# Last attention block of each batch: normalisation and output projection split into 128-column quarters

A Trainium2 kernel in raw Bass, reviewed for correctness before it was run.

## The reference

~~~python
import numpy as np
import jax
import jax.numpy as jnp
def _softmax(x, axis=-1):
    return jax.nn.softmax(x, axis=axis)
def _gelu(x):
    return jax.nn.gelu(x, approximate=True)
def _silu(x):
    return jax.nn.silu(x)
def _sigmoid(x):
    return jax.nn.sigmoid(x)
def _layernorm(x, axis=-1, eps=1e-05):
    m = jnp.mean(x, axis=axis, keepdims=True)
    v = jnp.var(x, axis=axis, keepdims=True)
    return (x - m) / jnp.sqrt(v + eps)
def _scatter_add(tgt, idx, src, axis=0):
    return tgt.at[idx].add(src)
def _segment_sum(src, seg, n):
    return jax.ops.segment_sum(src, seg, n)
kernel_name = 'mk_seq_preln_d1_jaxref_r4_0d9228'
def setup_inputs(seed: int=0):
    np.random.seed(seed)
    _w = jnp.asarray
    def _L0_attn_setup():
        import jax, jax.numpy as jnp
        import numpy as np
        BASE_FREQUENCY = 10000.0
        LRP = 17
        MIN_L = 1.0 - LRP / 100.0
        SDT_L = (BASE_FREQUENCY - MIN_L * BASE_FREQUENCY) * 2.0
        ARM_ATTENTION = 2.0
        HEADS_DIM = 64
        def _nrope(xs, base, angle_range):
            N, T, d = xs.shape
            half = d // 2
            inv_freq = base ** (-jnp.arange(half, dtype=jnp.float32) / half)
            pos = jnp.arange(T, dtype=jnp.float32)
            scale = angle_range / jnp.maximum(T - 1, 1)
            ang = pos[:, None] * inv_freq[None, :] * scale
            cos, sin = (jnp.cos(ang), jnp.sin(ang))
            x1, x2 = (xs[..., :half], xs[..., half:])
            return jnp.concatenate([x1 * cos - x2 * sin, x1 * sin + x2 * cos], axis=-1)
        key = jax.random.key(seed)
        ks = jax.random.split(key, 9)
        B, T, E = (4, 256, 256)
        x = jax.random.normal(ks[0], (B, T, E), dtype=jnp.float32)
        def w(k):
            return jax.random.normal(k, (E, E), dtype=jnp.float32) * 0.02
        z = jnp.zeros((E,), dtype=jnp.float32)
        return {'x': x, 'Wq': w(ks[1]), 'bq': z, 'Wk': w(ks[2]), 'bk': z, 'Wv': w(ks[3]), 'bv': z, 'Wo': w(ks[4]), 'bo': z, 'nrope_freq': jnp.zeros((1,), dtype=jnp.float32)}
    _L0_attn_in = _L0_attn_setup()
    def _L0_ffn_setup():
        import jax, jax.numpy as jnp
        import numpy as np
        B, T, D = (4, 1024, 256)
        E = 8
        TOP_K = 2
        FFN = 768
        HALF = FFN // 2
        def _kaiming_uniform(key, shape, fan_in):
            bound = 1.0 / np.sqrt(fan_in)
            return jax.random.uniform(key, shape, jnp.float32, -bound, bound)
        key = jax.random.key(seed)
        ks = jax.random.split(key, 7)
        x = jax.random.normal(ks[0], (B, T, D), jnp.float32)
        gate_w = _kaiming_uniform(ks[1], (E, D), D) * 0.01
        w_up = _kaiming_uniform(ks[2], (E, FFN, D), D)
        w_down = _kaiming_uniform(ks[3], (E, D, HALF), HALF)
        sg_gate = _kaiming_uniform(ks[4], (HALF, D), D)
        sg_up = _kaiming_uniform(ks[5], (HALF, D), D)
        sg_down = _kaiming_uniform(ks[6], (D, HALF), HALF)
        return {'x': x, 'gate_w': gate_w, 'w_up': w_up, 'w_down': w_down, 'sg_gate': sg_gate, 'sg_up': sg_up, 'sg_down': sg_down}
    _L0_ffn_in = _L0_ffn_setup()
    _d = {'L0_attn_x': _L0_attn_in['x'], 'L0_attn_Wq': _L0_attn_in['Wq'], 'L0_attn_bq': _L0_attn_in['bq'], 'L0_attn_Wk': _L0_attn_in['Wk'], 'L0_attn_bk': _L0_attn_in['bk'], 'L0_attn_Wv': _L0_attn_in['Wv'], 'L0_attn_bv': _L0_attn_in['bv'], 'L0_attn_Wo': _L0_attn_in['Wo'], 'L0_attn_bo': _L0_attn_in['bo'], 'L0_attn_nrope_freq': _L0_attn_in['nrope_freq'], 'L0_ffn_gate_w': _L0_ffn_in['gate_w'], 'L0_ffn_w_up': _L0_ffn_in['w_up'], 'L0_ffn_w_down': _L0_ffn_in['w_down'], 'L0_ffn_sg_gate': _L0_ffn_in['sg_gate'], 'L0_ffn_sg_up': _L0_ffn_in['sg_up'], 'L0_ffn_sg_down': _L0_ffn_in['sg_down']}
    _x0 = _d['L0_attn_x']
    _d['L0_attn_x'] = jax.random.normal(jax.random.fold_in(jax.random.key(seed), 1), (2, 2048, 256), dtype=_x0.dtype)
    del _x0
    return _d
def reference(L0_attn_x, L0_attn_Wq, L0_attn_bq, L0_attn_Wk, L0_attn_bk, L0_attn_Wv, L0_attn_bv, L0_attn_Wo, L0_attn_bo, L0_attn_nrope_freq, L0_ffn_gate_w, L0_ffn_w_up, L0_ffn_w_down, L0_ffn_sg_gate, L0_ffn_sg_up, L0_ffn_sg_down):
    def _L0_attn_ref(x, Wq, bq, Wk, bk, Wv, bv, Wo, bo, nrope_freq):
        import jax, jax.numpy as jnp
        import numpy as np
        BASE_FREQUENCY = 10000.0
        LRP = 17
        MIN_L = 1.0 - LRP / 100.0
        SDT_L = (BASE_FREQUENCY - MIN_L * BASE_FREQUENCY) * 2.0
        ARM_ATTENTION = 2.0
        HEADS_DIM = 64
        def _nrope(xs, base, angle_range):
            N, T, d = xs.shape
            half = d // 2
            inv_freq = base ** (-jnp.arange(half, dtype=jnp.float32) / half)
            pos = jnp.arange(T, dtype=jnp.float32)
            scale = angle_range / jnp.maximum(T - 1, 1)
            ang = pos[:, None] * inv_freq[None, :] * scale
            cos, sin = (jnp.cos(ang), jnp.sin(ang))
            x1, x2 = (xs[..., :half], xs[..., half:])
            return jnp.concatenate([x1 * cos - x2 * sin, x1 * sin + x2 * cos], axis=-1)
        B, T, E = x.shape
        HD = HEADS_DIM
        H = E // HD
        half = HD // 2
        q = (x @ Wq + bq).reshape(B, T, H, HD).transpose(0, 2, 1, 3)
        k = (x @ Wk + bk).reshape(B, T, H, HD).transpose(0, 2, 1, 3)
        v = (x @ Wv + bv).reshape(B, T, H, HD).transpose(0, 2, 1, 3)
        q_content, q_spatial = (q[..., :half], q[..., half:])
        k_content, k_spatial = (k[..., :half], k[..., half:])
        base = jax.nn.sigmoid(nrope_freq[0]) * SDT_L + MIN_L * BASE_FREQUENCY
        rng = ARM_ATTENTION * jnp.pi
        q_spatial = _nrope(q_spatial.reshape(B * H, T, half), base, rng).reshape(B, H, T, half)
        k_spatial = _nrope(k_spatial.reshape(B * H, T, half), base, rng).reshape(B, H, T, half)
        q = jnp.concatenate([q_content, q_spatial], axis=-1)
        k = jnp.concatenate([k_content, k_spatial], axis=-1)
        score = jnp.einsum('bhqd,bhkd->bhqk', q, k) / jnp.sqrt(jnp.float32(HD))
        attn = jax.nn.softmax(score, axis=-1)
        out = jnp.einsum('bhqk,bhkd->bhqd', attn, v)
        out = out.transpose(0, 2, 1, 3).reshape(B, T, E)
        return out @ Wo + bo
    def _L0_ffn_ref(x, gate_w, w_up, w_down, sg_gate, sg_up, sg_down):
        import jax, jax.numpy as jnp
        import numpy as np
        B, T, D = (4, 1024, 256)
        E = 8
        TOP_K = 2
        FFN = 768
        HALF = FFN // 2
        def _kaiming_uniform(key, shape, fan_in):
            bound = 1.0 / np.sqrt(fan_in)
            return jax.random.uniform(key, shape, jnp.float32, -bound, bound)
        b, t, d = x.shape
        xf = x.reshape(b * t, d)
        N = xf.shape[0]
        logits = xf @ gate_w.T
        topk_logits, topk_idx = jax.lax.top_k(logits, TOP_K)
        topk_w = jax.nn.softmax(topk_logits.astype(jnp.float32), axis=-1).astype(x.dtype)
        comb = jnp.zeros((N, E), x.dtype).at[jnp.arange(N)[:, None], topk_idx].add(topk_w)
        wg = w_up[:, :HALF, :]
        wu = w_up[:, HALF:, :]
        out = jnp.zeros_like(xf)
        for e in range(E):
            g = xf @ wg[e].T
            u = xf @ wu[e].T
            y = jax.nn.silu(g) * u @ w_down[e].T
            out = out + comb[:, e:e + 1] * y
        shared = jax.nn.silu(xf @ sg_gate.T) * (xf @ sg_up.T) @ sg_down.T
        return (shared + out).reshape(b, t, d)
    x = L0_attn_x
    x = x + _L0_attn_ref(_layernorm(x, axis=-1), L0_attn_Wq, L0_attn_bq, L0_attn_Wk, L0_attn_bk, L0_attn_Wv, L0_attn_bv, L0_attn_Wo, L0_attn_bo, L0_attn_nrope_freq)
    x = x + _L0_ffn_ref(_layernorm(x, axis=-1), L0_ffn_gate_w, L0_ffn_w_up, L0_ffn_w_down, L0_ffn_sg_gate, L0_ffn_sg_up, L0_ffn_sg_down)
    return x
_drawn_inputs = setup_inputs
def setup_inputs(seed=0):
    import zlib
    import numpy as np
    out = dict(_drawn_inputs(seed))
    spreads = {'L0_attn_bq': (0.0, 0.8),
     'L0_attn_bk': (0.0, 0.8),
     'L0_attn_bv': (0.0, 0.1),
     'L0_attn_bo': (0.0, 0.1)}
    factors = {'L0_attn_Wq': 8.0, 'L0_attn_Wk': 8.0, 'L0_attn_Wv': 8.0}
    for name, (base, spread) in spreads.items():
        noise = np.random.default_rng([zlib.crc32(name.encode()), seed]).standard_normal(out[name].shape)
        drawn = base * np.exp(spread * noise) if base else spread * noise
        out[name] = jnp.asarray(drawn.astype(out[name].dtype))
    for name, factor in factors.items():
        out[name] = (out[name] * factor).astype(out[name].dtype)
    return out
~~~

## The kernel before

This version passed the check below.

Parts that the change does not touch are left out, as marked.

~~~python
import concourse.bass as bass
from concourse import mybir
from contextlib import ExitStack
import numpy as np
def add_ffn_kernel(nc, x, wq, bq, wk, bk, wv, bv, wo, bo, freq, gate_t, experts, out):
    F32, F16, I32, U32 = mybir.dt.float32, mybir.dt.float16, mybir.dt.int32, mybir.dt.uint32
    ALU, ACT, AX = mybir.AluOpType, mybir.ActivationFunctionType, mybir.AxisListType
    ds = bass.ds
    P = 128
    N, D = x.shape
    B, H, HD = 2, 4, 64
    T = N // B
    NT, TB = N // P, T // P
    KD = D // P
    QB = 512
    NQ = T // QB
    NK = T // P
    HP = H // 2
    NBLK = B * NQ * HP
    RH = HD // 4
    EPS = 1e-5
    AHEAD = 1
    ROW = 2 + 2 * D
    WS = 16.0
    XS_ = 32.0
    NE, FF = 9, 384
    UPW = KD * 2 * FF
    DNW = 3 * D
    EARLY = 6
    CH = 2 * FF
    MT = 256
    SHARED_TILES = N // MT
    S1 = 12
    SLOT_TILES = 2 * N // MT + 7
    SDT = (10000.0 - (1.0 - 17 / 100.0) * 10000.0) * 2.0
    MINB = (1.0 - 17 / 100.0) * 10000.0
    ROT = 2.0 * np.pi / (T - 1)
    ctx = ExitStack()
    with ctx:
        def sb(name, shape, dt):
            return ctx.enter_context(nc.sbuf_tensor(name, shape, dt))
        def sem(name):
            return ctx.enter_context(nc.semaphore(name))
# ... lines 44 to 46 left out
        UPC, DNC = NE * UPW * 2, NE * DNW * 2
# ... lines 48 to 55 left out
        V = wide[:, UP16 + 4 * QK16:].bitcast(F32).rearrange("p (t d) -> p t d", t=TB)
# ... lines 57 to 60 left out
        accd = sb("accd", [P, 2, QB], F32)
        pvraw = sb("pvraw", [P, QB], F32)
        recip = sb("recip", [P, QB], F32)
        OT = sb("OT", [P, HP, QB], F32)
        stage = sb("stage", [P, 2, CH], F32)
# ... lines 66 to 86 left out
        wst = ring[:, 0:KD * 3 * D].rearrange("p (k n) -> p k n", k=KD)
        def slot(base, s, n):
            return ring[:, base + s * n:base + (s + 1) * n]
        xn = [slot(0, s, D) for s in range(2)]
        xh = [slot(512, s, D).bitcast(F16).rearrange("p (a d) -> p a d", a=2) for s in range(2)]
        xT = [slot(1024, s, D).bitcast(F16).rearrange("p (a c) -> p a c", a=4) for s in range(2)]
        qk = [slot(1536, s, 2 * D) for s in range(2)]
        ra = slot(2560, 0, 256).rearrange("p (h c j) -> p h c j", h=2 * H, c=2)
        rb = slot(2816, 0, 256).rearrange("p (h c j) -> p h c j", h=2 * H, c=2)
        qtok = [slot(3072, s, 256).bitcast(F16).rearrange("p (h c) -> p h c", h=H) for s in range(2)]
        ktok = [slot(3584, s, 256).bitcast(F16).rearrange("p (h c) -> p h c", h=H) for s in range(2)]
        zt = sb("zt", [P, ROW], F16)
        kept = sb("kept", [P, 2, 2], U32)
        ids = sb("ids", [P, 2, 2], U32)
        gate = sb("gate", [P, KD, 8], F32)
        tri = sb("tri", [P, P], F16)
        oneh = sb("oneh", [P, P], F16)
        iot = sb("iot", [P, SLOT_TILES + 16 + 8], F32)
        pos = sb("pos", [P, 2, NT], U32)
        wts = sb("wts", [P, 2, NT], F32)
        exid = sb("exid", [P, SLOT_TILES], I32)
        slots = nc.dram_tensor("slots", (SLOT_TILES * MT, ROW), F16, kind="Internal").ap()
        ytok = nc.dram_tensor("ytok", (2 * N + SLOT_TILES * MT, D), F32, kind="Internal").ap()
        qlo = [accp[:, s, 0:128].bitcast(F16).rearrange("p (h c) -> p h c", h=H) for s in range(2)]
        psum = ctx.enter_context(nc.psum_tensor("psum", [P, 8, 512], F32))
        banks = [psum[:, i, :] for i in range(8)]
        def half(i):
            return banks[i].bitcast(F16)
        def spair(s):
            return psum[:, 2 * s:2 * s + 2, :]
        xtp = [half(4 + s)[:, 0:512].rearrange("p (a c) -> p a c", a=4) for s in range(2)]
        q1ps = half(6)[:, 0:512].rearrange("p (h c) -> p h c", h=H)
        qlps = half(6)[0:HD, 512:1024].rearrange("p (h c) -> p h c", h=H)
        kps = half(7)[:, 0:512].rearrange("p (h c) -> p h c", h=H)
        mtps = half(7).rearrange("p (h c) -> p h c", h=2)
        pvps = banks[6]
        def upc(m, part):
            return w_up[:, ds(m * (4 * FF) + part * 2 * FF, 2 * FF)]
        x_in = [sem(f"x_in{b}") for b in range(B)]; f_in = sem("f_in"); w_in = sem("w_in"); b_in = sem("b_in"); k_in = sem("k_in")
        pset = sem("pset"); dset = sem("dset"); aset = sem("aset"); ln_ready = sem("ln_ready")
        dch = sem("dch"); sums_done = sem("sums_done"); mom = sem("mom"); w_high = sem("w_high"); pcos = sem("pcos"); root = sem("root")
        xn_ready = sem("xn_ready"); xhi_ready = sem("xhi_ready"); xlo_ready = sem("xlo_ready")
        xtp_ready = sem("xtp_ready"); xt_ready = sem("xt_ready")
        qkv_ready = sem("qkv_ready"); qk_ready = sem("qk_ready"); v_ready = sem("v_ready")
        ra_ready = sem("ra_ready"); rope_done = sem("rope_done")
        hi_done = sem("hi_done"); qlo_done = sem("qlo_done"); tr_q = sem("tr_q"); tr_k = sem("tr_k")
        q_stored = sem("q_stored"); k_stored = sem("k_stored")
        a_ready = sem("a_ready"); max_done = sem("max_done"); m8_done = sem("m8_done")
        negm = sem("negm"); mT_ready = sem("mT_ready"); mrow = sem("mrow")
        s_ready = sem("s_ready"); exp_done = sem("exp_done"); pv_done = sem("pv_done")
        pacc = sem("pacc"); dacc = sem("dacc"); accp_free = sem("accp_free")
        den_ready = sem("den_ready"); recip_done = sem("recip_done"); pv_copied = sem("pv_copied")
        ot_ready = sem("ot_ready"); wo_ready = sem("wo_ready"); wo_added = sem("wo_added")
        bo_added = sem("bo_added"); st_in = [sem(f"st_in{s}") for s in range(2)]; wh_done = sem("wh_done"); wl_done = sem("wl_done")
        z_out = sem("z_out"); e_out = sem("e_out"); done = sem("done"); g_in = sem("g_in")
        st2 = sem("st2"); rs2 = sem("rs2"); xn2_ready = sem("xn2_ready"); hi2 = sem("hi2"); lo2 = sem("lo2")
        t2_ready = sem("t2_ready"); xf_ready = sem("xf_ready"); lg_ready = sem("lg_ready"); top_v = sem("top_v")
        top_i = sem("top_i"); lg_kept = sem("lg_kept"); rch = sem("rch"); cnt_in = sem("cnt_in"); cnt = sem("cnt"); ew = sem("ew")
        placed = sem("placed"); routed = sem("routed"); w2_in = [sem(f"w2_in{s}") for s in range(4)]; w2h = sem("w2h"); w2l = sem("w2l")
        scat = [sem(f"scat{h}") for h in range(2)]; xr_in = [sem(f"xr_in{s}") for s in range(2)]; xtT = sem("xtT"); xte = sem("xte")
        g_ready = sem("g_ready"); u_ready = sem("u_ready"); silu = sem("silu"); h_ready = sem("h_ready")
        hh_ready = sem("hh_ready"); hl_ready = sem("hl_ready"); y_ready = sem("y_ready"); y_read = sem("y_read")
        y_out = [sem(f"y_out{s}") for s in range(2)]; gat = [sem(f"gat{g}") for g in range(SHARED_TILES)]; ids_set = sem("ids_set"); ids_kept = sem("ids_kept"); ids_moved = sem("ids_moved")
        weighed = sem("weighed"); comb = [[sem(f"comb_{n}{k}") for k in range(2)] for n in ("pool", "dve")]
        NORM, SPLIT, TURNX, PROJ, SPLITQK, STORE = 5, 4, 3, 2, 1, 0
        def reused(k):
            return not (isinstance(k, int) and k < 2)
        def schedule(e, b, *stages):
            def tick(k):
                for ahead, stage_ in stages:
                    if 0 <= k + ahead < TB:
                        stage_(b, k + ahead, (k + ahead) % 2)
            for k in range(-NORM, 0):
                tick(k)
            with e.Fori(0, (TB - NORM) // 2) as i:
                for j in range(2):
                    for ahead, stage_ in stages:
                        stage_(b, i * 2 + j + ahead, (j + ahead) % 2)
            for k in range((TB - NORM) // 2 * 2, TB):
                tick(k)
        def row_sums(dve, t):
            nc.vector.bn_stats(stats[:, ds(t, 1), :].rearrange("p a n -> p (a n)"),
                               xres[:, ds(t, 1), :].rearrange("p a d -> p (a d)")).then_inc(sums_done, 1)
        def moments(dve, t, c):
            st, mu, va = stats[:, ds(t, TB), :], mean[:, ds(t, TB)], var[:, :]
            dve.wait_ge(sums_done, c * TB + TB)
            nc.vector.tensor_tensor(dm[:, :], st[:, :, 1], st[:, :, 4], ALU.subtract).then_inc(mom, 1)
            nc.vector.tensor_tensor(mu, st[:, :, 1], st[:, :, 4], ALU.add).then_inc(mom, 1)
            nc.vector.tensor_tensor(va, st[:, :, 2], st[:, :, 5], ALU.add).then_inc(mom, 1)
            dve.wait_ge(mom, c * 7 + 3)
            nc.vector.tensor_tensor(dm[:, :], dm[:, :], dm[:, :], ALU.mult).then_inc(mom, 1)
            nc.vector.tensor_scalar(mu, mu, 0.5, None, ALU.mult).then_inc(mom, 1)
            dve.wait_ge(mom, c * 7 + 5)
            nc.vector.scalar_tensor_tensor(out=va, in0=dm[:, :], scalar=D / 4.0, in1=va,
                                           op0=ALU.mult, op1=ALU.add).then_inc(mom, 1)
            dve.wait_ge(mom, c * 7 + 6)
            nc.vector.tensor_scalar(va, va, 1.0 / D, EPS, ALU.mult, ALU.add).then_inc(mom, 1)
        def moments_root(act, c):
            act.wait_ge(mom, c * 7 + 7)
            nc.scalar.activation(var[:, :], var[:, :], ACT.Sqrt).then_inc(root, 1)
        def moments_end(dve, t, c):
            dve.wait_ge(root, c * 3 + 1)
            nc.vector.reciprocal(var[:, :], var[:, :]).then_inc(root, 1)
            dve.wait_ge(root, c * 3 + 2)
            nc.vector.tensor_copy(rstd[:, ds(t, TB)], var[:, :]).then_inc(root, 1)
            dve.wait_ge(root, c * 3 + 3)
        ROWS = [1, 2, 3, 3, 3, 3, 3, 3, 3, 3, 3, 2, 0, 0, 0, 0]
# ... lines 194 to 196 left out
        def blocks(e, b, prologue, block, last):
            n = b * (NQ * HP)
            prologue(n, b)
            block(n, b, 0, 0, (0, 1), False, None)
            with e.Fori(0, NQ - 1) as q:
                m = b * (2 * NQ - 2) + q * 2
                block(n + q * 2 + 1, b, q, 1, (q + 1, 0), False, m)
                block(n + q * 2 + 2, b, q + 1, 0, (q + 1, 1), True, m + 1)
            block(n + 2 * NQ - 1, b, NQ - 1, 1, None, False, None)
            last(n, b)
        block_ = nc.Block()
# ... lines 208 to 237 left out
        def _(pool):
            pool.memset(idf[:, :], 0.0).then_inc(pset, 1)
            pool.memset(idh[:, :], 0.0).then_inc(pset, 1)
            pool.iota(jpos[:, 0:RH], pattern=[[1, RH]], base=0, channel_multiplier=0,
                      allow_small_or_imprecise_dtypes=True).then_inc(pset, 1)
            pool.iota(jpos[:, RH:RH + TB], pattern=[[P, TB]], base=0, channel_multiplier=1,
                      allow_small_or_imprecise_dtypes=True).then_inc(pset, 1)
            pool.wait_ge(pset, 4)
            for m in (idf, idh):
# ... lines 247 to 260 left out
            pool.iota(iot[:, 0:SLOT_TILES], pattern=[[1, SLOT_TILES]], base=0, channel_multiplier=0,
                      allow_small_or_imprecise_dtypes=True).then_inc(pset, 1)
            pool.iota(iot[:, SLOT_TILES:SLOT_TILES + 16], pattern=[[MT, 16]], base=0, channel_multiplier=0,
                      allow_small_or_imprecise_dtypes=True).then_inc(pset, 1)
            pool.wait_ge(pset, 17)
            pool.affine_select(out=tri[:, :], in_=tri[:, :], compare_op=ALU.is_gt, fill=0.0,
                               base=0, pattern=[[1, P]], channel_multiplier=-1).then_inc(pset, 1)
            pool.sem_inc(accp_free, 1)
            for ahead in (rope_done, pacc):
                pool.sem_inc(ahead, AHEAD)
            def none(b, k, s):
                pass
            def rope(b, k, s):
                g = b * TB + k
                X = qk[s].rearrange("p (h c j) -> p h c j", h=2 * H, c=4)[:, :, 2:4, :]
                cb = cos[:, ds(k, 1), :].unsqueeze(2).broadcast_to([P, 2 * H, 2, RH])
                sbb = sin[:, ds(k, 1), :].unsqueeze(2).broadcast_to([P, 2 * H, 2, RH])
                pool.wait_ge(qk_ready, g + 1)
                pool.wait_ge(rope_done, (g) * 2 + AHEAD)
                pool.tensor_tensor(ra, X, cb, ALU.mult).then_inc(ra_ready, 1)
                pool.tensor_tensor(rb, X, sbb, ALU.mult).then_inc(ra_ready, 1)
# ... lines 282 to 290 left out
            def block(n, b, q, hp, nxt, add, m):
                pool.wait_ge(accp_free, n + 1)
                for j in range(1, 13):
# ... lines 294 to 296 left out
                    else:
                        pool.wait_ge(pacc, n * 12 + j - 1 + AHEAD)
                        pool.tensor_tensor(accp[:, :, :], accp[:, :, :], Pr[:, j % 4, :, :], ALU.add).then_inc(pacc, 1)
            pool.wait_ge(aset, 5)
# ... lines 301 to 310 left out
        def _(act):
            for ahead in (q_stored, pv_copied):
                act.sem_inc(ahead, AHEAD)
            act.dma_start(sm[:, 0:1], freq.rearrange("(a n) -> a n", a=1).broadcast_to([P, 1])).then_inc(f_in, 16)
            for i, v in enumerate((bq, bk, bv)):
# ... lines 316 to 342 left out
            def s3(b, k, s):
                g = b * TB + k
                act.wait_ge(rope_done, (g + 1) * 2 + AHEAD)
                qv = qk[s][:, 0:D].rearrange("p (h c) -> p h c", h=H)
                kv = qk[s][:, D:2 * D].rearrange("p (h c) -> p h c", h=H)
# ... lines 348 to 357 left out
            def block(n, b, q, hp, nxt, add, m):
                for kt in range(NK):
                    act.wait_ge(s_ready, n * NK + kt + 1)
                    if kt == 0:
                        act.wait_ge(pacc, n * 12 + AHEAD)
                    elif kt < 3:
                        act.wait_ge(dacc, n * 3 + 1)
                    elif kt == 3:
                        act.wait_ge(dacc, n * 3 + 3)
                    else:
                        act.wait_ge(pacc, n * 12 + max(kt - 4, 1) + AHEAD)
                    nc.scalar.activation(Pr[:, kt % 4, :, :], spair(kt % 2), ACT.Exp, scale=HD ** -0.5).then_inc(exp_done, 1)
                    if kt == 5 and m is not None:
                        act.wait_ge(st_in[1 - hp], b * ((NQ - 1) * 16) + (q + (hp == 1)) * 16)
                        nc.scalar.activation(upc(m, 0), stage[:, 1 - hp, :], ACT.Copy, scale=XS_).then_inc(wh_done, 1)
                act.wait_ge(pv_done, n + 1)
                act.wait_ge(ot_ready, n + AHEAD)
                nc.scalar.activation(pvraw[:, :], pvps, ACT.Copy).then_inc(pv_copied, 1)
            with act.Fori(0, B) as b:
                schedule(act, b, (SPLIT, s1), (TURNX, s1b), (SPLITQK, s3), (STORE, s3b))
                blocks(act, b, none, block, lambda n, b: moments_root(act, b + 1))
        @block_.vector
        def _(dve):
# ... lines 381 to 399 left out
            PI = 3.1415925
# ... lines 401 to 410 left out
            dve.wait_ge(b_in, 64)
            nc.vector.sem_inc(dacc, 3)
            for ahead in (ot_ready, recip_done, k_stored, wo_added):
                dve.sem_inc(ahead, AHEAD)
            def s1(b, k, s):
                g = b * TB + k
# ... lines 417 to 457 left out
            def reciprocals(n, j):
                dve.wait_ge(den_ready, n + AHEAD)
                nc.vector.reciprocal(recip[:, j * P:(j + 1) * P], banks[7][:, j * P:(j + 1) * P]).then_inc(recip_done, 1)
            def normed(n, hp):
                dve.wait_ge(recip_done, n * 4 + AHEAD)
                dve.wait_ge(pv_copied, n + AHEAD)
                nc.vector.tensor_tensor(OT[:, hp, :], pvraw[:, :], recip[:, :], ALU.mult).then_inc(ot_ready, 1)
            def add_out(b, q, r):
                dve.wait_ge(wo_ready, (b * NQ + q) * 2 + r + 1)
                xs = xres[:, ds(b * TB + q * 4 + 2 * r, 2), :]
                nc.vector.tensor_tensor(xs, banks[7][:, :].rearrange("p (a d) -> p a d", a=2), xs, ALU.add).then_inc(wo_added, 1)
            def prologue(n, b):
                for a in range(32):
                    row_max(n, a)
                max_col(n)
                max_row(n, b, 0, 0)
            def block(n, b, q, hp, nxt, add, m):
                for kt in range(NK):
                    if kt < 4 and (hp or add):
                        reciprocals(n, kt)
                    if kt == 4 and (hp or add):
                        normed(n, 1 - hp)
                    if nxt:
                        for a in rows_of(kt):
                            row_max(n + 1, a)
                    if add and kt == OUT0:
                        dve.wait_ge(bo_added, b * 4 + 4)
                        add_out(b, q - 1, 0)
                    if add and kt == OUT1:
                        add_out(b, q - 1, 1)
                    if hp and 8 <= kt < 12:
                        if kt == 8:
                            dve.wait_ge(x_in[1], 32)
                            dve.wait_ge(wo_added, b * (2 * NQ) + AHEAD)
                        row_sums(dve, b * -TB + (q * 4 + (TB + kt - 8)))
                    if hp and not nxt and kt == 12:
                        moments(dve, b * -TB + TB, b + 1)
                    if nxt and kt == 11:
                        max_col(n + 1)
                    if nxt and kt == TURN:
                        max_row(n + 1, b, *nxt)
                    if kt == 12 and m is not None:
                        dve.wait_ge(wh_done, m + 1)
                        nc.vector.scalar_tensor_tensor(out=upc(m, 1), in0=stage[:, 1 - hp, :], scalar=XS_, in1=upc(m, 0),
                                                       op0=ALU.mult, op1=ALU.subtract).then_inc(wl_done, 1)
                    if kt == 14:
                        dve.wait_ge(exp_done, n * NK + 15)
                        nc.vector.tensor_tensor(accd[:, :, :], Pr[:, 1, :, :], Pr[:, 2, :, :], ALU.add).then_inc(dacc, 1)
                        dve.wait_ge(pacc, n * 12 + 12 + AHEAD)
                        dve.wait_ge(dacc, n * 3 + 4)
                        nc.vector.tensor_tensor(accd[:, :, :], accd[:, :, :], accp[:, :, :], ALU.add).then_inc(dacc, 1)
                        dve.wait_ge(dacc, n * 3 + 5)
                        nc.vector.sem_inc(accp_free, 1)
                dve.wait_ge(exp_done, n * NK + 16)
                nc.vector.tensor_tensor(accd[:, :, :], accd[:, :, :], Pr[:, 3, :, :], ALU.add).then_inc(dacc, 1)
            def last(n, b):
                for j in range(4):
                    reciprocals(n + 8, j)
                normed(n + 8, 1)
                moments_end(dve, b * -TB + TB, b + 1)
                add_out(b, NQ - 1, 0)
                add_out(b, NQ - 1, 1)
            with dve.Fori(0, B) as b:
                schedule(dve, b, (NORM, s1), (SPLIT, s1b), (PROJ, s2), (STORE, s3b), (SPLITQK, s3))
                blocks(dve, b, prologue, block, last)
        @block_.tensor
        def _(pe):
            pe.sem_inc(den_ready, AHEAD)
            pe.wait_ge(pset, 18)
            pe.wait_ge(ln_ready, 1)
            pe.wait_ge(k_in, 16)
            def s1(b, k, s):
                g = b * TB + k
                pe.wait_ge(xlo_ready, g + 1)
                if reused(k):
                    pe.wait_ge(xt_ready, g - 1)
                for a in range(4):
                    m = nc.tensor.transpose(xtp[s][:, a, :], xh[s][:, a // 2, (a % 2) * P:(a % 2 + 1) * P], idh[:, :])
                m.then_inc(xtp_ready, 1)
            def s2(b, k, s):
                g = b * TB + k
                pe.wait_ge(xt_ready, g + 1)
                if reused(k):
                    pe.wait_ge(v_ready, g - 1)
                parts = [(xp, wp, c) for xp, wp in ((0, 0), (0, 1), (1, 0)) for c in range(KD)]
                for o, (bank, lo, hi) in enumerate(((2 * s, 0, 2 * D), (2 * s + 1, 2 * D, 3 * D))):
                    for j, (xp, wp, c) in enumerate(parts):
                        m = nc.tensor.matmul(banks[bank][:, 0:hi - lo], xT[s][:, 2 * xp + c, :], wqkv[:, wp, c, lo:hi],
                                             start=(j == 0), stop=(j == len(parts) - 1))
                m.then_inc(qkv_ready, 1)
            def s3(b, k, s):
                g = b * TB + k
                pe.wait_ge(qlo_done, (g + 1) * 2)
                pe.wait_ge(k_stored, g * 2 + AHEAD)
                for h in range(H):
                    m = nc.tensor.transpose(kps[:, h, :], ktok[s][:, h, :], idh[:, :])
                m.then_inc(tr_k, 1)
                pe.wait_ge(q_stored, g * 2 + AHEAD)
                for h in range(H):
                    nc.tensor.transpose(q1ps[:, h, :], qtok[s][:, h, :], idh[:, :])
                for h in range(H):
                    m = nc.tensor.transpose(qlps[:, h, :], qlo[s][:, h, :], idh[:, :])
                m.then_inc(tr_q, 1)
            def a_mm(n, q, hp, a):
                hh, qt, kc = a // 16, a // 4 % 4, a % 4
                h = 2 * hp + hh
                if a >= 2:
                    pe.wait_ge(max_done, n * 32 + a - 1)
                nc.tensor.matmul(banks[4 + a % 2][:, :], Q1[:, h, ds(q * QB + qt * P, P)], K1[:, h, kc * 512:(kc + 1) * 512],
                                 start=True, stop=True).then_inc(a_ready, 1)
            def m_turn(n):
                pe.wait_ge(negm, n + 1)
                for j in range(8):
                    m = nc.tensor.transpose(mtps[:, j // 4, (j % 4) * P:(j % 4 + 1) * P], mt[:, j, :], idh[:, :])
                m.then_inc(mT_ready, 1)
            def scores(n, q, hp, kt, between=None):
                for hh in range(2):
                    if hh and between:
                        between()
                    h = 2 * hp + hh
                    o = banks[2 * (kt % 2) + hh][:, :]
                    nc.tensor.matmul(o, K1[:, h, kt * P:(kt + 1) * P], Q1[:, h, ds(q * QB, QB)], start=True, stop=False)
                    m = nc.tensor.matmul(o, K2[:, h, kt * P:(kt + 1) * P], Q2[:, h, ds(q * QB, QB)], start=False, stop=True)
                m.then_inc(s_ready, 1)
            def sums(n):
                pe.wait_ge(dacc, n * 3 + 3)
                for hh in range(2):
                    m = nc.tensor.matmul(banks[7][hh * HD:(hh + 1) * HD, :], ones[:, :], accd[:, hh, :], start=True, stop=True)
                m.then_inc(den_ready, 1)
            def out_proj(b, q, r):
                for j in range(2):
                    c = 2 * r + j
                    for hp in range(HP):
                        m = nc.tensor.matmul(banks[7][:, j * D:(j + 1) * D], OT[:, hp, c * P:(c + 1) * P], wo_sb[:, hp, :],
                                             start=(hp == 0), stop=(hp == HP - 1))
                m.then_inc(wo_ready, 1)
            def prologue(n, b):
                pe.wait_ge(q_stored, (b + 1) * (2 * TB) + AHEAD)
                pe.wait_ge(k_stored, (b + 1) * (2 * TB) + AHEAD)
                for a in range(32):
                    a_mm(n, 0, 0, a)
                pe.wait_ge(wo_added, b * (2 * NQ) + AHEAD)
                m_turn(n)
                pe.wait_ge(mrow, n + 1)
                scores(n, 0, 0, 0)
                scores(n, 0, 0, 1)
            def block(n, b, q, hp, nxt, add, m):
                for kt in range(NK):
                    rows = rows_of(kt) if nxt else []
                    def next_row():
                        if rows:
                            a_mm(n + 1, nxt[0], nxt[1], rows.pop(0))
                    if add and kt == OUT0:
                        pe.wait_ge(ot_ready, n + AHEAD)
                        out_proj(b, q - 1, 0)
                    if add and kt == OUT1:
                        pe.wait_ge(wo_added, (b * NQ + q - 1) * 2 + 1 + AHEAD)
                        out_proj(b, q - 1, 1)
                    if nxt and kt == TURN:
                        if add:
                            pe.wait_ge(wo_added, (b * NQ + q) * 2 + AHEAD)
                        elif hp:
                            pe.wait_ge(recip_done, n * 4 + AHEAD)
                        m_turn(n + 1)
                    if kt:
                        next_row()
                    pe.wait_ge(exp_done, n * NK + kt + 1)
                    if kt == 0:
                        pe.wait_ge(pv_copied, n + AHEAD)
                    for hh in range(2):
                        h = 2 * hp + hh
                        m = nc.tensor.matmul(banks[6][hh * HD:(hh + 1) * HD, :], V[:, kt, h * HD:(h + 1) * HD],
                                             Pr[:, kt % 4, hh, :], start=(kt == 0), stop=(kt == NK - 1))
                    if kt == NK - 1:
                        m.then_inc(pv_done, 1)
                    if kt == 0 and (hp or add):
                        sums(n)
                    next_row()
                    if kt < NK - 2:
                        scores(n, q, hp, kt + 2, next_row)
                    elif nxt:
                        if kt == NK - 2:
                            pe.wait_ge(mrow, n + 2)
                        scores(n + 1, nxt[0], nxt[1], kt + 2 - NK, next_row)
                    while rows:
                        next_row()
            def last(n, b):
                sums(n + 8)
                pe.wait_ge(ot_ready, n + 8 + AHEAD)
                out_proj(b, NQ - 1, 0)
                pe.wait_ge(wo_added, (b * NQ + NQ - 1) * 2 + 1 + AHEAD)
                out_proj(b, NQ - 1, 1)
            with pe.Fori(0, B) as b:
                schedule(pe, b, (TURNX, s1), (PROJ, s2), (STORE, s3))
                blocks(pe, b, prologue, block, last)
        block_.__exit__(None, None, None)
        NP2 = NT // 2
        FIRST = TB // 3 + 1
        xn2 = [ring[:, (3 + s) * 2 * D:(4 + s) * 2 * D] for s in range(4)]
        xf = [(accp, accd)[s // 2][:, s % 2, :].rearrange("p (k c) -> p k c", k=2 * KD) for s in range(4)]
        st_w = [stage[:, 0, :], stage[:, 1, :], ring[:, 0:CH], ring[:, CH:2 * CH]]
        spare = [stage[:, :, :].rearrange("p a n -> p (a n)"), OT[:, :, :].rearrange("p a n -> p (a n)"),
                 wqkv[:, :, :, :].rearrange("p a k n -> p (a k n)").bitcast(F32)]
        def col(i, n=NT * 8, o=0):
            m, j = (0, i) if i < 6 else (1, i - 6) if i < 10 else (2, i - 10)
            return spare[m][:, j * 256 + o:j * 256 + o + n]
        lg = col(12).rearrange("p (t e) -> p t e", e=8)
        v8 = col(0).rearrange("p (t e) -> p t e", e=8)
        i8 = col(1).bitcast(U32).rearrange("p (t e) -> p t e", e=8)
        i8f = col(2, NT * 2).rearrange("p (t k) -> p t k", k=2)
        oh = [col(3 + k).rearrange("p (t e) -> p t e", e=8) for k in range(2)]
        m16 = col(5, 128).bitcast(F16)
        tot = col(6).rearrange("p (e t) -> p e t", e=8)
        inc = col(7).rearrange("p (e t) -> p e t", e=8)
        cmp = col(8, 128).rearrange("p (e j) -> p e j", e=8)
        nt = col(9, 8)
        endt = col(9, 8, 8)
        start = col(9, 8, 16)
        off = col(10).rearrange("p (t e) -> p t e", e=8)
        prod = [col(11 + k).rearrange("p (t e) -> p t e", e=8) for k in range(2)]
        posf = col(13, NT * 2).rearrange("p (k t) -> p k t", k=2)
        tcmp = col(14, SLOT_TILES * 7).rearrange("p (j e) -> p j e", e=7)
        dif = col(13, 32, 64)
        edif = col(13, 32, 96)
        one = col(13, 32, 128)
        exf = col(13, SLOT_TILES, 160)
        LATE = 2 * (NE - EARLY)
        def late(i, part):
            return upc(2 * EARLY + i, part)
        def dnc(e, part):
            return w_dn[:, ds(e * (2 * DNW), 2 * DNW)].rearrange("p (k a d) -> p k a d", k=3, a=2)[:, :, part, :]
        def source(d):
            return NE * UPW + d * DNW
        def piece(i):
            if i < LATE:
                return (2 * EARLY + i) * CH, (late(i, 0), late(i, 1)), lambda v: v
            return source(i - LATE), (dnc(i - LATE, 0), dnc(i - LATE, 1)), lambda v: v.rearrange("p (k d) -> p k d", k=3)
        def flow(*stages):
            for k in range(-3, NP2):
                for ahead, stage_ in stages:
                    if 0 <= k + ahead < NP2:
                        stage_(k + ahead, (k + ahead) % 4)
        prep = nc.Block()
        prep.__enter__()
# ... lines 702 to 781 left out
        XT = [part(0, s, 512).bitcast(F16).rearrange("p (a c t) -> p a c t", a=2, c=KD) for s in range(2)]
        SG = [part(1024, s, MT) for s in range(2)]
        HF = [part(1536, s, MT) for s in range(2)]
        HH = [part(2048, s, 384).bitcast(F16).rearrange("p (f t) -> p f t", f=3) for s in range(2)]
        HL = [part(2816, s, 384).bitcast(F16).rearrange("p (f t) -> p f t", f=3) for s in range(2)]
# ... lines 787 to 789 left out
        GROW = 8 * D
# ... lines 791 to 795 left out
        ST, RT = SHARED_TILES, SLOT_TILES
        def tiles(e, load, up, down, evac, t0, c0, n, written_out=False):
            def at(i, j):
                return t0 + i, (c0 + j) % 2, c0 + i
            def step(i, j, more=True, before=True):
                up(*at(i, j), (lambda: load(*at(i + 1, j + 1))) if more else None,
                   (lambda: (down(*at(i - 1, j - 1)), evac(*at(i - 1, j - 1)))) if before else None)
            load(*at(0, 0))
            step(0, 0, before=False)
            step(1, 1)
            pairs = 0 if written_out else (n - 3) // 2
# ... lines 807 to 815 left out
        GROUPS = [[g for g in range(ST) if g % 3 == 1 and g < ST - 2], [g for g in range(ST) if g % 3 != 1 or g >= ST - 2]]
# ... lines 817 to 849 left out
        def _(pool):
            pool.wait_ge(e_out, 16)
            ids_of = wide[:, UPC + DNC:UPC + DNC + NT * ROW].bitcast(U32).rearrange("p (t n) -> p t n", t=NT)[:, :, 0]
            TH = NT // 2
# ... lines 854 to 907 left out
        def _(act):
# ... lines 909 to 930 left out
            nc.scalar.activation(edif, dif, ACT.Exp).then_inc(ew, 1)
            tiles(act, *make(True), 0, 0, S1)
            tiles(act, *make(False), 0, S1, RT)
            tiles(act, *make(True), S1, S1 + RT, ST - S1)
        @moe.vector
        def _(dve):
# ... lines 937 to 972 left out
            link(nc.vector.tensor_copy(pos[:, :, :], posf))
            dve.sem_inc(placed, 1)
            link(nc.vector.tensor_tensor(tcmp, iot[:, 0:SLOT_TILES].unsqueeze(2).broadcast_to([P, SLOT_TILES, 7]),
                                         endt[:, 0:7].unsqueeze(1).broadcast_to([P, SLOT_TILES, 7]), ALU.is_ge))
# ... lines 977 to 982 left out
            link(nc.vector.tensor_tensor(wts[:, 1, :], edif, wts[:, 0, :], ALU.mult))
            dve.sem_inc(routed, 1)
            def combine(n):
                g = GROUPS[1][n]
# ... lines 987 to 996 left out
            def make(shared, more=None):
# ... lines 998 to 1020 left out
                return nothing, up, nothing, evac
            tiles(dve, *make(True), 0, 0, S1)
            tiles(dve, *make(False), 0, S1, RT)
            tiles(dve, *make(True, combine), S1, S1 + RT, ST - S1, written_out=True)
            combine(len(GROUPS[1]) - 1)
        @moe.tensor
        def _(pe):
# ... lines 1028 to 1078 left out
            pe.wait_ge(cnt_in, 1)
            nc.tensor.matmul(banks[6][:, 0:NT * 8], tri[:, :], m16, start=True, stop=True)
            nc.tensor.matmul(banks[7][:, 0:NT * 8], oneh[:, :], m16, start=True, stop=True).then_inc(cnt, 1)
            tiles(pe, *make(True), 0, 0, S1)
            pe.wait_ge(routed, 1)
            tiles(pe, *make(False), 0, S1, RT)
            tiles(pe, *make(True), S1, S1 + RT, ST - S1)
        moe.__exit__(None, None, None)
_INS = ["x", "wq", "bq", "wk", "bk", "wv", "bv", "wo", "bo", "freq", "gate_t", "experts"]
def kernel(L0_attn_x, L0_attn_Wq, L0_attn_bq, L0_attn_Wk, L0_attn_bk, L0_attn_Wv, L0_attn_bv, L0_attn_Wo, L0_attn_bo,
# ... lines 1089 to 1094 left out
    D, P = x.shape[-1], 128
# ... lines 1096 to 1100 left out
    given = dict(x=x.reshape(-1, D), wq=L0_attn_Wq, bq=L0_attn_bq, wk=L0_attn_Wk, bk=L0_attn_bk, wv=L0_attn_Wv,
                 bv=L0_attn_bv, wo=L0_attn_Wo, bo=L0_attn_bo, freq=L0_attn_nrope_freq,
                 gate_t=_np.asarray(L0_ffn_gate_w).T, experts=_np.concatenate([up, down], 1))
    nc = _bacc.Bacc("TRN2", target_bir_lowering=False, num_devices=1)
    arrays, args = {}, []
    for name in _INS:
        a = _np.ascontiguousarray(given[name])
        arrays[f"in_{name}"] = a
        args.append(nc.dram_tensor(f"in_{name}", a.shape, _mybir.dt.from_np(a.dtype), kind="ExternalInput").ap())
    args.append(nc.dram_tensor("out_rows", (x.size // D, D), _mybir.dt.float32, kind="ExternalOutput").ap())
# ... lines 1111 to 1114 left out
~~~

## The change

At the end of each batch nothing is left to hide the chain of reciprocals, normalisation and output projection, so the tensor engine idles until the whole 512-column block is normalised. The change normalises `OT[:, 1, :]` one 128-column quarter at a time, right after that quarter's reciprocal. It signals each quarter on a new semaphore `quarter`. For r = 0, `out_proj` then starts on row group `c` as soon as quarter `c` is ready, and `ot_ready` is still raised once per `last` for its other waiters.

~~~diff
--- before.py
+++ after.py
@@ -135,9 +135,9 @@
         negm = sem("negm"); mT_ready = sem("mT_ready"); mrow = sem("mrow")
         s_ready = sem("s_ready"); exp_done = sem("exp_done"); pv_done = sem("pv_done")
         pacc = sem("pacc"); dacc = sem("dacc"); accp_free = sem("accp_free")
         den_ready = sem("den_ready"); recip_done = sem("recip_done"); pv_copied = sem("pv_copied")
-        ot_ready = sem("ot_ready"); wo_ready = sem("wo_ready"); wo_added = sem("wo_added")
+        ot_ready = sem("ot_ready"); quarter = sem("quarter"); wo_ready = sem("wo_ready"); wo_added = sem("wo_added")
         bo_added = sem("bo_added"); st_in = [sem(f"st_in{s}") for s in range(2)]; wh_done = sem("wh_done"); wl_done = sem("wl_done")
         z_out = sem("z_out"); e_out = sem("e_out"); done = sem("done"); g_in = sem("g_in")
         st2 = sem("st2"); rs2 = sem("rs2"); xn2_ready = sem("xn2_ready"); hi2 = sem("hi2"); lo2 = sem("lo2")
         t2_ready = sem("t2_ready"); xf_ready = sem("xf_ready"); lg_ready = sem("lg_ready"); top_v = sem("top_v")
@@ -510,11 +510,16 @@
                         nc.vector.sem_inc(accp_free, 1)
                 dve.wait_ge(exp_done, n * NK + 16)
                 nc.vector.tensor_tensor(accd[:, :, :], accd[:, :, :], Pr[:, 3, :, :], ALU.add).then_inc(dacc, 1)
             def last(n, b):
+                dve.wait_ge(pv_copied, n + 8 + AHEAD)
                 for j in range(4):
                     reciprocals(n + 8, j)
-                normed(n + 8, 1)
+                    dve.wait_ge(recip_done, (n + 7) * 4 + (j + 1 + AHEAD))
+                    nc.vector.tensor_tensor(OT[:, 1, j * P:(j + 1) * P], pvraw[:, j * P:(j + 1) * P],
+                                            recip[:, j * P:(j + 1) * P], ALU.mult).then_inc(quarter, 1)
+                dve.wait_ge(quarter, b * 4 + 4)
+                dve.sem_inc(ot_ready, 1)
                 moments_end(dve, b * -TB + TB, b + 1)
                 add_out(b, NQ - 1, 0)
                 add_out(b, NQ - 1, 1)
             with dve.Fori(0, B) as b:
@@ -583,11 +588,13 @@
                 pe.wait_ge(dacc, n * 3 + 3)
                 for hh in range(2):
                     m = nc.tensor.matmul(banks[7][hh * HD:(hh + 1) * HD, :], ones[:, :], accd[:, hh, :], start=True, stop=True)
                 m.then_inc(den_ready, 1)
-            def out_proj(b, q, r):
+            def out_proj(b, q, r, by_quarters=False):
                 for j in range(2):
                     c = 2 * r + j
+                    if by_quarters:
+                        pe.wait_ge(quarter, b * 4 + (c + 1))
                     for hp in range(HP):
                         m = nc.tensor.matmul(banks[7][:, j * D:(j + 1) * D], OT[:, hp, c * P:(c + 1) * P], wo_sb[:, hp, :],
                                              start=(hp == 0), stop=(hp == HP - 1))
                 m.then_inc(wo_ready, 1)
@@ -642,12 +649,11 @@
                     while rows:
                         next_row()
             def last(n, b):
                 sums(n + 8)
-                pe.wait_ge(ot_ready, n + 8 + AHEAD)
-                out_proj(b, NQ - 1, 0)
+                out_proj(b, NQ - 1, 0, True)
                 pe.wait_ge(wo_added, (b * NQ + NQ - 1) * 2 + 1 + AHEAD)
-                out_proj(b, NQ - 1, 1)
+                out_proj(b, NQ - 1, 1, True)
             with pe.Fori(0, B) as b:
                 schedule(pe, b, (TURNX, s1), (PROJ, s2), (STORE, s3))
                 blocks(pe, b, prologue, block, last)
         block_.__exit__(None, None, None)
~~~

## The check

The check is the build for the chip, then a run in the instruction-level simulator with its race detector on. The run must end, and the outputs must be finite and agree with the reference within bounds. The ways it can end:

A. it passes
B. a data race: two accesses to the same memory (SBUF, PSUM or DRAM) that nothing orders, a PSUM bank conflict among them
C. a semaphore race: a wait that different increments can meet, or an increment or clear that is not ordered with a wait and can change what the wait sees
D. deadlock or hang: instructions wait on each other for ever, whether the build finds the cycle, the simulator stops, or the run times out
E. NaN or inf turns up in an output or on the way
F. wrong values: finite, but they differ from the reference by more than the check allows
G. a read of memory that was never written or still holds another tile's data, or an access out of bounds
H. the build refuses the kernel: no space, an operand or instruction that the hardware rules do not allow, or a check of the builder such as low-precision accumulation
I. the chip stops the program with an error

## The review, before the run

**Semaphore counts.** NQ = 4 and HP = 2, so each batch has 8 blocks and n = 8b in `last`.
- `recip_done` starts at AHEAD = 1 and gains 4 per normalised block, so it stands at (n+7)*4 + 1 when `last` begins. After reciprocal j it is (n+7)*4 + j + 2, which is exactly the new wait `(n + 7) * 4 + (j + 1 + AHEAD)`. The total after the batch is unchanged.
- `quarter` gains 4 per batch, all from the vector engine. The tensor engine waits for b*4 + c + 1 with c = 2r + j, so 1..4 and then 5..8. These match.
- `ot_ready` still gains one per `last`. The scalar engine's `act.wait_ge(ot_ready, n + AHEAD)` before rewriting `pvraw` in the next batch is met only after `dve.wait_ge(quarter, b * 4 + 4)`. Safe.
- No wait in the vector engine's quarter loop depends on the new projections, so there is no cycle. One extra semaphore on roughly 120 visible ones stays under the 256 on the core, of which some are reserved.

**SBUF.**
- `pvraw`: the wait on `pv_copied` at n + 8 + AHEAD now comes before the loop and covers all four multiplies.
- `recip`: each quarter is waited for before it is read.
- `OT[:, 1, quarter]`: its previous reader is the projection of q = NQ-2. The vector engine passed that projection's `wo_ready` in `add_out`, so there is no write-after-read hazard.
- `OT[:, 0, :]` is written by `normed(n, 0)` in the final block, earlier on the vector queue than any `quarter` increment. Its `ot_ready` completion is not waited for directly by the tensor engine. The quarter multiplies follow it on the same engine, and `sums` waits for `dacc`, whose third increment also comes later.

**PSUM bank 7, the place of least trust.** This bank holds two things in turn.
- `sums(n + 8)` writes the softmax denominators over all 512 columns of `banks[7]`.
- `reciprocals(n + 8, j)` reads `banks[7][:, j * P:(j + 1) * P]`, 128 columns at a time.
- `out_proj` writes `banks[7][:, j * D:(j + 1) * D]` with D = 256, into the same bank.

Before the change, `pe.wait_ge(ot_ready, n + 8 + AHEAD)` ordered the projection after `normed`, and `normed` waited for all four reciprocals. That wait therefore also protected the denominators. It is gone from `last`.

With numbers for r = 0:
- c = 0: the tensor engine passes `quarter` >= b*4 + 1. Only reciprocal 0 (columns 0:128) is known to be finished. Its matmuls write columns 0:256, while the vector engine goes straight on to reciprocal 1, which reads columns 128:256. Nothing orders the two.
- c = 1: the tensor engine passes `quarter` >= b*4 + 2 and writes columns 256:512. Reciprocals 2 and 3 read 256:384 and 384:512 and are not covered by that wait.

The quarters signal that a slice of `OT` is ready. They do not signal that the destination columns have been drained. A projection quarter is 256 columns wide and a denominator quarter is 128, so even the columns do not line up.

The two are also likely to overlap in time. Reciprocal 1 sits directly behind the multiply that raises `quarter`, and its `den_ready` wait is already met. The PSUM page of the Trainium skill adds that a tensor write and a vector read in one bank and quadrant collide even at disjoint columns. Both span all 128 partitions here.

If the matmul wins, reciprocals are taken of projected values, so later quarters of `OT` come out wrong but probably finite. With the race detector on, the unordered access should be reported first.

r = 1 is safe: `pe.wait_ge(wo_added, ...)` follows `add_out`, which is queued after all four reciprocals.

**Other points.** The slices are in bounds, and dtypes and instruction kinds are the same as before. The split does not change the arithmetic when ordered.

Chances: A 3%, B 91%, C 1%, D 1%, E 1%, F 2%, G 0.5%, H 0.2%, I 0.3%.

Forecast: B

## The result

The version failed with a data race.

~~~text
PsumBankConflict: PSUM bank conflict (core 0): PE WRITE(psum) and the earlier DVE READ(psum) both use PSUM bank 7, partitions 0-31, and nothing orders them: the earlier instruction is DVE instruction #539 and engine PE is only synchronized with DVE instructions through #538. Two engines may not access one 2048-byte PSUM bank within the same 32-partition quadrant at the same time, reads included and whether or not their bytes overlap (here partitions 0-127 on DVE and 0-127 on PE): the bank is one single-ported RAM per partition and the hardware does not arbitrate. On trn2 the NEFF runs to completion and NRT reports TRAINIUM_NC_ERROR_TYPE_PSUM_COLLISION (NRT_EXEC_COMPLETED_WITH_ERR, code 1004), a colliding read can return corrupted data and a colliding Activation or DVE write is mostly dropped; measured for every pairing of a PE write, an Activation read or write and a DVE read or write in one block, clean across quadrants and across banks. Order the two with a semaphore wait, or put them on different banks. (neuron-cc's scheduler fences such pairs, in a pass concourse does not run; Tile serializes the accesses to each PSUM bank.)
Prior Instruction I-2907 : DVE Reciprocal wait:S[den_ready]>=R[DVE_tmp_2897] out=[dt.float32@recip_set+128:[[512, 128], [1, 128]]] in=[dt.float32@psum_set+3712:[[4096, 128], [1, 128]]]  update:S[recip_done]++1
Current Instruction I-4744 :  PE Matmult wait:S[quarter]>=R[PE_tmp_4741] out=[dt.float32@psum_set+3584:[[4096, 128], [1, 256]]] in=[dt.float32@wo_sb_set:[[512, 128], [1, 256]], dt.float32@OT_set:[[1024, 128], [1, 128]]] start_tensor_calc=True stop_tensor_calc=False tile_size=(128, 128) tile_position=(0, 0) 
~~~

## The repair

A later version passed the same check. Against the failing version:

~~~diff
--- before.py
+++ after.py
@@ -456,22 +456,22 @@
                 dve.wait_ge(mT_ready, n + 1)
                 nc.vector.tensor_copy(Q2[HD:HD + 1, 2 * hp:2 * hp + 2, ds(q * QB, QB)], mtps[HD:HD + 1]).then_inc(mrow, 1)
             def reciprocals(n, j):
                 dve.wait_ge(den_ready, n + AHEAD)
                 nc.vector.reciprocal(recip[:, j * P:(j + 1) * P], banks[7][:, j * P:(j + 1) * P]).then_inc(recip_done, 1)
             def normed(n, hp):
                 dve.wait_ge(recip_done, n * 4 + AHEAD)
                 dve.wait_ge(pv_copied, n + AHEAD)
                 nc.vector.tensor_tensor(OT[:, hp, :], pvraw[:, :], recip[:, :], ALU.mult).then_inc(ot_ready, 1)
-            def add_out(b, q, r):
+            def add_out(b, q, r, bank=banks[7]):
                 dve.wait_ge(wo_ready, (b * NQ + q) * 2 + r + 1)
                 xs = xres[:, ds(b * TB + q * 4 + 2 * r, 2), :]
-                nc.vector.tensor_tensor(xs, banks[7][:, :].rearrange("p (a d) -> p a d", a=2), xs, ALU.add).then_inc(wo_added, 1)
+                nc.vector.tensor_tensor(xs, bank.rearrange("p (a d) -> p a d", a=2), xs, ALU.add).then_inc(wo_added, 1)
             def prologue(n, b):
                 for a in range(32):
                     row_max(n, a)
                 max_col(n)
                 max_row(n, b, 0, 0)
             def block(n, b, q, hp, nxt, add, m):
                 for kt in range(NK):
                     if kt < 4 and (hp or add):
                         reciprocals(n, kt)
@@ -514,20 +514,20 @@
                 dve.wait_ge(pv_copied, n + 8 + AHEAD)
                 for j in range(4):
                     reciprocals(n + 8, j)
                     dve.wait_ge(recip_done, (n + 7) * 4 + (j + 1 + AHEAD))
                     nc.vector.tensor_tensor(OT[:, 1, j * P:(j + 1) * P], pvraw[:, j * P:(j + 1) * P],
                                             recip[:, j * P:(j + 1) * P], ALU.mult).then_inc(quarter, 1)
                 dve.wait_ge(quarter, b * 4 + 4)
                 dve.sem_inc(ot_ready, 1)
                 moments_end(dve, b * -TB + TB, b + 1)
-                add_out(b, NQ - 1, 0)
-                add_out(b, NQ - 1, 1)
+                add_out(b, NQ - 1, 0, banks[0])
+                add_out(b, NQ - 1, 1, banks[1])
             with dve.Fori(0, B) as b:
                 schedule(dve, b, (NORM, s1), (SPLIT, s1b), (PROJ, s2), (STORE, s3b), (SPLITQK, s3))
                 blocks(dve, b, prologue, block, last)
         @block_.tensor
         def _(pe):
             pe.sem_inc(den_ready, AHEAD)
             pe.wait_ge(pset, 18)
             pe.wait_ge(ln_ready, 1)
             pe.wait_ge(k_in, 16)
@@ -583,25 +583,25 @@
                     o = banks[2 * (kt % 2) + hh][:, :]
                     nc.tensor.matmul(o, K1[:, h, kt * P:(kt + 1) * P], Q1[:, h, ds(q * QB, QB)], start=True, stop=False)
                     m = nc.tensor.matmul(o, K2[:, h, kt * P:(kt + 1) * P], Q2[:, h, ds(q * QB, QB)], start=False, stop=True)
                 m.then_inc(s_ready, 1)
             def sums(n):
                 pe.wait_ge(dacc, n * 3 + 3)
                 for hh in range(2):
                     m = nc.tensor.matmul(banks[7][hh * HD:(hh + 1) * HD, :], ones[:, :], accd[:, hh, :], start=True, stop=True)
                 m.then_inc(den_ready, 1)
-            def out_proj(b, q, r, by_quarters=False):
+            def out_proj(b, q, r, bank=banks[7], by_quarters=False):
                 for j in range(2):
                     c = 2 * r + j
                     if by_quarters:
                         pe.wait_ge(quarter, b * 4 + (c + 1))
                     for hp in range(HP):
-                        m = nc.tensor.matmul(banks[7][:, j * D:(j + 1) * D], OT[:, hp, c * P:(c + 1) * P], wo_sb[:, hp, :],
+                        m = nc.tensor.matmul(bank[:, j * D:(j + 1) * D], OT[:, hp, c * P:(c + 1) * P], wo_sb[:, hp, :],
                                              start=(hp == 0), stop=(hp == HP - 1))
                 m.then_inc(wo_ready, 1)
             def prologue(n, b):
                 pe.wait_ge(q_stored, (b + 1) * (2 * TB) + AHEAD)
                 pe.wait_ge(k_stored, (b + 1) * (2 * TB) + AHEAD)
                 for a in range(32):
                     a_mm(n, 0, 0, a)
                 pe.wait_ge(wo_added, b * (2 * NQ) + AHEAD)
                 m_turn(n)
@@ -644,21 +644,20 @@
                         scores(n, q, hp, kt + 2, next_row)
                     elif nxt:
                         if kt == NK - 2:
                             pe.wait_ge(mrow, n + 2)
                         scores(n + 1, nxt[0], nxt[1], kt + 2 - NK, next_row)
                     while rows:
                         next_row()
             def last(n, b):
                 sums(n + 8)
-                out_proj(b, NQ - 1, 0, True)
-                pe.wait_ge(wo_added, (b * NQ + NQ - 1) * 2 + 1 + AHEAD)
-                out_proj(b, NQ - 1, 1, True)
+                for r in range(2):
+                    out_proj(b, NQ - 1, r, banks[r], True)
             with pe.Fori(0, B) as b:
                 schedule(pe, b, (TURNX, s1), (PROJ, s2), (STORE, s3))
                 blocks(pe, b, prologue, block, last)
         block_.__exit__(None, None, None)
         NP2 = NT // 2
         FIRST = TB // 3 + 1
         xn2 = [ring[:, (3 + s) * 2 * D:(4 + s) * 2 * D] for s in range(4)]
         xf = [(accp, accd)[s // 2][:, s % 2, :].rearrange("p (k c) -> p k c", k=2 * KD) for s in range(4)]
         st_w = [stage[:, 0, :], stage[:, 1, :], ring[:, 0:CH], ring[:, CH:2 * CH]]
~~~

## Which parts matter

Each of these was run through the same check:

- only the part of the repair at lines 465 to 468 (from `def add_out(b, q, r):`) of the failing version: failed with a data race, as before
- the repair without its part at lines 523 to 524 (from `add_out(b, NQ - 1, 0)`) of the failing version: gave wrong values ("output 0 (2, 2048, 256): relative error 9.753e-01 (under 2e-2 is asked for); farthest at (0, 2038, 77): 8.071334838867188 for -2.6751089096069336")
- the repair without its part at lines 598 to 598 (from `m = nc.tensor.matmul(banks[7][:, j * D:(j + 1) * D], OT[:, hp, c * P:(`) of the failing version: failed with a data race, as before

## Why

In the last block of each batch, PSUM bank 7 holds the softmax denominators. `sums(n + 8)` writes them over all 512 columns. The vector engine then drains them 128 columns at a time with `nc.vector.reciprocal(recip[:, j * P:(j + 1) * P], banks[7][:, j * P:(j + 1) * P])`. The output projection writes the same bank: `banks[7][:, j * D:(j + 1) * D]`, 256 columns per step.

Before the change, `pe.wait_ge(ot_ready, n + 8 + AHEAD)` stood ahead of the projection. `ot_ready` was raised by `normed`, which waited for all four reciprocals. That one wait therefore said two things: `OT` is ready to be read, and bank 7 is drained. The change replaced it with `pe.wait_ge(quarter, b * 4 + (c + 1))`, which keeps the first meaning, one quarter at a time; of the second it says only that reciprocals 0 to c have read their columns.

The vector queue in the new `last` runs reciprocal 0, multiply 0, reciprocal 1, multiply 1, and so on. Multiply 0 raises `quarter` and releases the projection of c = 0. Reciprocal 1 comes after that increment, so nothing orders it before the matmul.

The addresses in the message match. Bank 7 starts at element 7 × 512 = 3584.
- The prior instruction reads `psum_set+3712`, 128 wide. That is 3584 + 128, columns 128:256, so j = 1; its output `recip_set+128` agrees.
- The current matmul writes `psum_set+3584`, 256 wide, which is columns 0:256. It reads `OT_set` at offset 0, so it is c = 0, hp = 0.

PE is synchronized through DVE #538 and the reciprocal is #539. This fits multiply 0 followed by reciprocal 1. The ranges also share columns 128:256, so the fault is an overwrite of unread denominators and not only a shared bank. By the same counting c = 1 may write columns 256:512 after two quarters, with nothing ordering it after reciprocals 2 and 3.

The repair moves the destination. `out_proj` takes a `bank`, the matmul writes `bank[:, j * D:(j + 1) * D]`, the tensor side's `last` passes `banks[r]`, and the vector side calls `add_out` with `banks[0]` and `banks[1]`. The early projection no longer touches the denominators.

Banks 0 and 1 are free by then. Their last use in the batch is the scores of kt = 14, and the tensor engine waits for `exp_done` up to n * NK + 16 before the last value matmuls. This is a cure: the conflicting access is gone, and the overlap is kept.

The runs of parts fit this.
- The `add_out` parameter alone changes nothing, because its default is `banks[7]`; the race remained.
- Without the edit to the matmul line, the projection still writes bank 7; the race remained.
- Without the two `add_out` calls, the race is gone but the vector engine adds bank 7 instead of the projection. The values are wrong, with the farthest error at row 2038, inside the last 512 rows (1536 to 2047).

Dropping `pe.wait_ge(wo_added, ...)` between the two halves is not what cures the race. It becomes possible because r = 0 and r = 1 no longer share a bank. Keeping it should also pass (not run).

Lines that order the next batch's first use of banks 0 and 1 after `add_out` are partly left out. The repaired version's pass is the evidence there.

## On a chip

It would do harm on a chip whenever the accesses overlap or the matmul lands first. The Trainium skill's PSUM page says that a tensor write and a vector read at the same time in one bank and quadrant are not arbitrated, that the run ends with status 1004, and that a colliding read mostly returns wrong data. The code adds that columns 128:256 are overwritten before they are read if the matmul wins; how often that happens on hardware is not shown.

## The review in hindsight

The review was right, and its numbers name the pair that the tool reported: the c = 0 matmul writing columns 0:256 against reciprocal 1 reading columns 128:256.

The deciding step was to ask what else the removed wait had been protecting: "That wait therefore also protected the denominators. It is gone from `last`." The review had already found that the semaphore counts for `quarter`, `recip_done` and `ot_ready` all match. It did not take matching counts as proof that the bank was free.

It then compared the widths of the two users, 256 columns per projection step against 128 per reciprocal. That shows the overlap reaches the same bytes and is more than a matter of sharing a bank.

It also separated r = 1, which the `wo_added` wait protected, from r = 0, which had no such wait. The reported matmul is in r = 0. No real flaw shows against the runs.

## What to carry to other kernels

When a coarse wait is replaced by finer ones, list everything the old wait ordered, including the release of the destination buffer, and check that each item still has a wait. A signal that an operand slice is ready does not by itself say that the bank to be written has been drained. In PSUM, check by bank and quadrant, since disjoint columns of one bank still conflict between engines. If the output moves to another bank, move its writer and its reader together: here, moving only the writer gave wrong values and no race.
